# PSUM bank reassignment for edge weights and node-block transposes, with edge-weight products and attribute reloads issued further ahead in the later layers

A Trainium2 kernel in raw Bass, reviewed for correctness before it was run.

## The reference

~~~python
import numpy as np
import jax
import jax.numpy as jnp
def _softmax(x, axis=-1):
    return jax.nn.softmax(x, axis=axis)
def _gelu(x):
    return jax.nn.gelu(x, approximate=True)
def _silu(x):
    return jax.nn.silu(x)
def _sigmoid(x):
    return jax.nn.sigmoid(x)
def _layernorm(x, axis=-1, eps=1e-05):
    m = jnp.mean(x, axis=axis, keepdims=True)
    v = jnp.var(x, axis=axis, keepdims=True)
    return (x - m) / jnp.sqrt(v + eps)
def _scatter_add(tgt, idx, src, axis=0):
    return tgt.at[idx].add(src)
def _segment_sum(src, seg, n):
    return jax.ops.segment_sum(src, seg, n)
kernel_name = 'mk_gnn_resnorm_d1_gnn_r16_c835c6'
def setup_inputs(seed: int=0):
    np.random.seed(seed)
    _w = jnp.asarray
    def _rec_inputs():
        import jax
        import jax.numpy as jnp
        _gk = jax.random.key(seed)
        x = -0.0006008 + 1.001 * jax.random.normal(jax.random.fold_in(_gk, 1), (6250, 256), jnp.float32)
        src = jax.random.randint(jax.random.fold_in(_gk, 2), (100000,), 0, 6250, jnp.int32)
        dst = jnp.minimum((6250 * jax.random.uniform(jax.random.fold_in(_gk, 3), (100000,)) ** 2.0).astype(jnp.int32), 99999)
        _o = jnp.argsort(dst, stable=True)
        src = src[_o]
        dst = dst[_o]
        edge_attr_32 = 0.000398968 + 1.00027 * jax.random.normal(jax.random.fold_in(_gk, 11), (100000, 32), jnp.float32)
        edge_type_3 = jax.random.randint(jax.random.fold_in(_gk, 13), (100000,), 0, 3, jnp.int32)
        return (x, src, dst, edge_attr_32, edge_type_3)
    x, src, dst, edge_attr_32, edge_type_3 = _rec_inputs()
    def _L0_gnn_setup():
        import jax, jax.numpy as jnp
        import numpy as np
        N_NODES = 625
        N_EDGES = 10000
        D = 256
        NUM_REL = 3
        NUM_DISTS = 32
        N_LAYERS = 3
        def _gcn_forward(x, edge_index, edge_type, edge_attr, weights, roots, biases, edge_w, edge_b):
            n = x.shape[0]
            src, dst = (edge_index[0], edge_index[1])
            ew = edge_attr @ edge_w + edge_b
            rel_masks = [(edge_type == i).astype(x.dtype) for i in range(NUM_REL)]
            inv_cnt = [1.0 / jnp.maximum(jax.ops.segment_sum(m, dst, num_segments=n), 1.0) for m in rel_masks]
            for l in range(N_LAYERS):
                residual = x
                msg = jax.nn.relu(x[src] * ew)
                out = jnp.zeros((n, D), dtype=x.dtype)
                for i in range(NUM_REL):
                    h = jax.ops.segment_sum(msg * rel_masks[i][:, None], dst, num_segments=n)
                    h = h * inv_cnt[i][:, None]
                    out = out + h @ weights[l, i]
                out = out + x @ roots[l] + biases[l]
                x = residual + jax.nn.relu(out)
            return x
        key = jax.random.key(seed)
        ks = jax.random.split(key, 12)
        s = 1.0 / np.sqrt(D)
        inp = {'x': jax.random.normal(ks[0], (N_NODES, D), dtype=jnp.float32), 'edge_index': jax.random.randint(ks[1], (2, N_EDGES), 0, N_NODES, dtype=jnp.int32), 'edge_type': jax.random.randint(ks[2], (N_EDGES,), 0, NUM_REL, dtype=jnp.int32), 'edge_attr': jax.random.normal(ks[3], (N_EDGES, NUM_DISTS), dtype=jnp.float32), 'weights': jax.random.normal(ks[4], (N_LAYERS, NUM_REL, D, D), dtype=jnp.float32) * s, 'roots': jax.random.normal(ks[5], (N_LAYERS, D, D), dtype=jnp.float32) * s, 'biases': jax.random.normal(ks[6], (N_LAYERS, D), dtype=jnp.float32) * 0.01, 'edge_w': jax.random.normal(ks[7], (NUM_DISTS, D), dtype=jnp.float32) * (1.0 / np.sqrt(NUM_DISTS)), 'edge_b': jax.random.normal(ks[8], (D,), dtype=jnp.float32) * 0.01}
        return inp
    _L0_gnn_all = _L0_gnn_setup()
    _L0_gnn_in = {k: v for k, v in _L0_gnn_all.items() if k in ('weights', 'roots', 'biases', 'edge_w', 'edge_b')}
    del _L0_gnn_all
    return {'x': x, 'src': src, 'dst': dst, 'edge_attr_32': edge_attr_32, 'edge_type_3': edge_type_3, 'L0_gnn_weights': _L0_gnn_in['weights'], 'L0_gnn_roots': _L0_gnn_in['roots'], 'L0_gnn_biases': _L0_gnn_in['biases'], 'L0_gnn_edge_w': _L0_gnn_in['edge_w'], 'L0_gnn_edge_b': _L0_gnn_in['edge_b']}
def reference(x, src, dst, edge_attr_32, edge_type_3, L0_gnn_weights, L0_gnn_roots, L0_gnn_biases, L0_gnn_edge_w, L0_gnn_edge_b):
    import jax
    import jax.numpy as jnp
    def _L0_gnn_ref(x, edge_index, edge_type, edge_attr, weights, roots, biases, edge_w, edge_b):
        import jax, jax.numpy as jnp
        import numpy as np
        N_NODES = 625
        N_EDGES = 10000
        D = 256
        NUM_REL = 3
        NUM_DISTS = 32
        N_LAYERS = 3
        def _gcn_forward(x, edge_index, edge_type, edge_attr, weights, roots, biases, edge_w, edge_b):
            n = x.shape[0]
            src, dst = (edge_index[0], edge_index[1])
            ew = edge_attr @ edge_w + edge_b
            rel_masks = [(edge_type == i).astype(x.dtype) for i in range(NUM_REL)]
            inv_cnt = [1.0 / jnp.maximum(jax.ops.segment_sum(m, dst, num_segments=n), 1.0) for m in rel_masks]
            for l in range(N_LAYERS):
                residual = x
                msg = jax.nn.relu(x[src] * ew)
                out = jnp.zeros((n, D), dtype=x.dtype)
                for i in range(NUM_REL):
                    h = jax.ops.segment_sum(msg * rel_masks[i][:, None], dst, num_segments=n)
                    h = h * inv_cnt[i][:, None]
                    out = out + h @ weights[l, i]
                out = out + x @ roots[l] + biases[l]
                x = residual + jax.nn.relu(out)
            return x
        return _gcn_forward(x, edge_index, edge_type, edge_attr, weights, roots, biases, edge_w, edge_b)
    edge_index = jnp.stack([src, dst])
    x = _layernorm(x + _L0_gnn_ref(x, edge_index, edge_type_3, edge_attr_32, L0_gnn_weights, L0_gnn_roots, L0_gnn_biases, L0_gnn_edge_w, L0_gnn_edge_b), axis=-1)
    return x
_drawn_inputs = setup_inputs
def setup_inputs(seed=0):
    import zlib
    import numpy as np
    out = dict(_drawn_inputs(seed))
    spreads = {}
    factors = {'L0_gnn_biases': 8.0, 'L0_gnn_edge_b': 8.0}
    for name, (base, spread) in spreads.items():
        noise = np.random.default_rng([zlib.crc32(name.encode()), seed]).standard_normal(out[name].shape)
        drawn = base * np.exp(spread * noise) if base else spread * noise
        out[name] = jnp.asarray(drawn.astype(out[name].dtype))
    for name, factor in factors.items():
        out[name] = (out[name] * factor).astype(out[name].dtype)
    return out
~~~

## The kernel before

This version passed the check below.

Parts that the change does not touch are left out, as marked.

~~~python
import concourse.bass as bass
from concourse import mybir
from contextlib import ExitStack
def head_tile(g):
    return 4 * g + 2 if g < 195 else 0
def quad(j):
    return (j - 2) // 4 if j >= 2 else 195
def plan():
    rest = [g for g in range(195) if not 7 <= g < 22]
    order = [rest[i // 2] if i % 2 == 0 else rest[-1 - i // 2] for i in range(len(rest))]
    order += list(range(7, 22)) + [195]
    place = [4 * order.index(quad(j)) + j - head_tile(quad(j)) for j in range(782)]
    def tile(node, way):
        u = min(1.0, max(0.0, node / 6250.0)) ** 0.5
        return min(782.0, max(0.0, 781.25 * u + way * 6 * (100000 * u * (1 - u)) ** 0.5 / 128))
    spans = [(int(tile(128 * k - 32, -1)) if k else 0, min(782, int(tile(128 * (k + 1), 1)) + 1)) for k in range(49)]
    ready = sorted((max(place[a:b]) // 2 + 3, k) for k, (a, b) in enumerate(spans))
    starts, last = [], -4
    for i, (q, k) in enumerate(ready):
        q = max(q, last + 6)
        q += q % 2 if q < 390 else 0
        starts.append(q)
# ... lines 23 to 45 left out
def gnn_program(nc, x_in, src, dst, edge_attr, edge_type, weights, roots, biases, edge_w, edge_b,
                src_t, dst_t, typ_t, head, head7, head4, due, out):
    F32, F32R, BF16, I32 = mybir.dt.float32, mybir.dt.float32r, mybir.dt.bfloat16, mybir.dt.int32
    ALU = mybir.AluOpType
    ACT = mybir.ActivationFunctionType
    AX = mybir.AxisListType
    DVE = mybir.EngineType.DVE
    N, E, D, R, L = 6250, 100000, 256, 3, 3
    NT = 782
    LAST = E - 128 * (NT - 1)
    NP = NT // 2
    CH = 7
    CL = NT - 128 * (CH - 1)
    WN = 32
    WK = WN * R
    ACC = N * R + WK
    NB = 49
    NLAST = N - 128 * (NB - 1)
    NG = NQ = 196
    XR, SR, TR, AR = 12, 8, 3, 6
    XB, XT, TB = 4, 2, 4
    PAD = 1000000
    BR = 196
    HW = 12
    HIGH = -4096
    x1 = nc.dram_tensor("x1", (N, D), F32).ap()
    x2 = nc.dram_tensor("x2", (N, D), F32).ap()
    attr_t = nc.dram_tensor("attr_t", (NG, 64, 512), F32).ap()
    HR = 128 * R * NB
    sums = nc.dram_tensor("sums", (HR + 128, D), F32).ap()
    xs = [x_in, x1, x2, out]
    order, _, _, blocks, starts, first = plan()
    def rows(k):
        return 128 if blocks[k] < NB - 1 else NLAST
    def tiles_of(g):
        return 4 if g < NG - 1 else NT - 4 * (NG - 1)
    def ring(l, i, depth, per):
        n = l * per + i
        return n % depth, n // depth + 1
    ctx = ExitStack()
    with ctx:
        def sb(name, shape, dt=F32):
            return ctx.enter_context(nc.sbuf_tensor(name, shape, dt))
        def sem(name):
            return ctx.enter_context(nc.semaphore(name))
# ... lines 91 to 99 left out
        S = sb("S", [128, SR, WK])
        at = sb("at", [128, TR, 512], F32R)
        hs = sb("hs", [128, 3, 4, 64])
        W = sb("W", [128, 8, D])
# ... lines 104 to 120 left out
        eps = sb("eps", [128, 1])
        xblk = sb("xblk", [128, XB, D])
        xT = sb("xT", [128, XT, D])
        t = sb("t", [128, TB, D])
# ... lines 125 to 136 left out
        HZ = (128 * R * NB + 128) // 2 * D // 128
        reach = [min(p for p in range(NG) if first[order[p]] <= k < first[order[p]] + 4) for k in range(NB)]
        early = [k for k in range(NB) if reach[k] < 5]
        later = sorted((k for k in range(NB) if k not in early), key=lambda k: reach[k])
        clear_step = {}
        for i, k in enumerate(later):
            clear_step[max(1 + i, 2 * reach[k] - 12)] = k
        assert early == [0, 1, 2, 3] + list(range(early[4], NB)) and len(clear_step) == len(later)
        assert all(P0 >= 384 * 4 and P0 + 4 * NT + 2 * D <= 384 * early[4] for k in early)
        assert [clear_step[q] for q in sorted(clear_step)] == later
        assert all(q < 2 * reach[k] for q, k in clear_step.items())
        def cleared(q):
            return 2 + sum(2 * reach[k] <= q for k in later)
        def columns(k):
            return 384 * k, 384 * k + 384 if k < NB - 1 else ACC
        bank = [ctx.enter_context(nc.psum_tensor(f"bank{i}", [128, 512], F32)) for i in range(8)]
        pE = bank[0:2]
        pA = bank[2:4]
        pT = bank[4]
        pH = bank[5]
        steps_of = bank[5][:, 0:148]
        pD = bank[6:8]
        s_cst, s_id, s_zc, s_one, s_ez = (sem(n) for n in ("s_cst", "s_id", "s_zc", "s_one", "s_ez"))
        s_src, s_dst, s_typ, s_ew, s_due = (sem(n) for n in ("s_src", "s_dst", "s_typ", "s_eww", "s_due"))
        s_hd, s_br = sem("s_hd"), sem("s_br")
        s_pf, s_pt, s_pc, s_wsb = (sem(n) for n in ("s_pf", "s_pt", "s_pc", "s_wsb"))
        s_ch = sem("s_ch")
        s_z0 = sem("s_z0")
        s_flag = sem("s_flag")
        s_g = sems("s_g", XR)
        s_e, s_m, s_r, s_S, s_sc, s_acc = (sem(n) for n in ("s_e", "s_m", "s_r", "s_S", "s_sc", "s_acc"))
        s_an = sems("s_an", 3)
        s_hi, s_lo, s_tr, s_atc = sem("s_hi"), sem("s_lo"), sem("s_tr"), sem("s_atc")
        s_ao = sems("s_ao", TR)
        s_at = sems("s_at", TR)
        s_oh, s_ob, s_cn, s_cm, s_inv, s_df = (sem(n) for n in (
            "s_oh", "s_ob", "s_cn", "s_cm", "s_inv", "s_df"))
        s_w = sem("s_w")
        s_xl = sems("s_xl", XB)
        s_x0 = sems("s_x0", 2)
        s_xt, s_xc, s_d0, s_d1, s_f0, s_f1, s_nm, s_z = (sem(n) for n in (
            "s_xt", "s_xc", "s_d0", "s_d1", "s_f0", "s_f1", "s_nm", "s_z"))
        s_rd, s_ax = sem("s_rd"), sem("s_ax")
        s_dc = sems("s_dc", TB)
# ... lines 181 to 194 left out
        def attrs(g):
            return 16 * (g // 3 + 1) + (16 if g % 3 == short % 3 and g >= short else 0)
        def starting(q, lag):
            return [k for k in range(NB) if starts[k] + lag == q]
        def wide(l, k):
            return l == 0 and k < NB - 4 and starts[k + 1] - starts[k] >= 6
        def turn_step(k):
            return starts[k] - (2 if k < NB - 1 else 7)
        def mix_step(l, k, m):
            if m == 0 and k == NB - 1:
                return NP - 2
            return starts[k] + (2 * m if wide(l, k) else 1 + m)
        def products(k, m):
            b = pD[m // 2] if k < NB - 1 else (pT, pT, pE[0], pE[1])[m]
            return b[0:rows(k), 256 * (m % 2):256 * (m % 2) + 256]
        def acc_by(k):
            return min(NT, 2 * (starts[k] - 2))
        def slot(l, j):
            return 4 * ((l * NQ + j // 4) % (SR // 4)) + j % 4
        end = starts[-1] + 16
        G_x, G_sum = xg[:, 0, :], xg[:, 3, :]
        G_w, G_at = xg[0:33, 1, :], xg[0:33, 2, 0:128]
        G_eq, G_eqb, G_tri = xg[:, 4, 0:128], xg[:, 4, 128:256], xg[:, 5, 0:128]
        G_h = xg[:, 6:9, :]
        G_key, G_lo, G_hb, G_bef, G_ok, G_row, G_dump = (xg[:, 9, c:c + 1] for c in range(7))
        G_inv = xg[:, 9, 8:11]
        G_src, G_dst, G_node, G_hi, G_typ = (xg[:, 9, c:c + 1].bitcast(I32) for c in range(12, 17))
        G_one = xg[:, 5, 128:256].bitcast(BF16)[:, 0:147]
        G_an = hs[:, 0, 0, 0:32]
        G_T = t[:, 0:4, :].rearrange("p a (b c) -> p (a b) c", c=128)
        G_t, G_x0, G_xb = xT[:, 0, :], xT[:, 1, :], xblk[:, 0, :]
        G_pk, G_pc = bank[0][:, 256:384], pH[:, 0:147]
        def start_steps():
            return [
# ... lines 229 to 251 left out
        def edge_steps(l, n):
            steps = [
                ("load", lambda e, i: e.dma_start(G_an[0:n, :], edge_attr[bass.ds(i * 128, n), :])),
                ("pe", lambda e, i: e.transpose(pT[0:32, 0:128], G_an, ident[:, :])),
                ("act", lambda e, i: e.activation(G_at[0:32, :], pT[0:32, 0:128], ACT.Copy)),
                ("pe", lambda e, i: e.matmul(pE[0][:, 0:256], G_at, G_w, start=True, stop=True)),
                ("dve", lambda e, i: e.tensor_copy(G_src, col(idx, i))),
                ("dve", lambda e, i: e.tensor_copy(G_lo, col(lo, i))),
                ("load", lambda e, i: e.dma_start(G_node[0:n, :], dst[bass.ds(i * 128, n)]
                                                  .rearrange("(p a) -> p a", a=1))),
                ("load", lambda e, i: e.dma_start(G_typ[0:n, :], edge_type[bass.ds(i * 128, n)]
                                                  .rearrange("(p a) -> p a", a=1))),
                ("dve", lambda e, i: e.tensor_scalar(G_hi, G_node, 7, None, ALU.logical_shift_right)),
                ("dve", lambda e, i: e.scalar_tensor_tensor(G_hb, G_hi, 3.0, G_typ, ALU.mult, ALU.add)),
                (f"swdge{l}", lambda e, i: e.indirect_dma_start(
                    out=G_x, out_offset=None, in_=xs[l],
                    in_offset=bass.IndirectOffsetOnAxis(ap=G_src, axis=0))),
                ("dve", lambda e, i: e.tensor_tensor(G_x, G_x, pE[0][:, 0:256], ALU.mult)),
                ("act", lambda e, i: e.activation(G_x, G_x, ACT.Relu)),
                ("dve", lambda e, i: e.scalar_tensor_tensor(G_key, G_hb, 128.0, G_lo, ALU.mult, ALU.subtract)),
                ("dve", lambda e, i: e.tensor_scalar(G_key, G_key, 0.5, None, ALU.add)),
                ("pe", lambda e, i: e.matmul(G_pk, G_key.to_broadcast([128, 128]), ident[:, :],
                                             start=True, stop=True)),
                ("dve", lambda e, i: e.tensor_scalar(G_eq, G_pk, G_key, None, ALU.is_equal)),
                ("dve", lambda e, i: e.tensor_tensor(G_eqb, G_eq, G_tri, ALU.mult)),
                ("dve", lambda e, i: e.tensor_reduce(G_bef, G_eqb, AX.X, ALU.add)),
                ("dve", lambda e, i: e.tensor_scalar(G_ok, G_key, float(HR), None, ALU.is_lt)),
                ("dve", lambda e, i: e.scalar_tensor_tensor(G_ok, G_bef, 0.5, G_ok, ALU.is_lt, ALU.mult)),
                ("dve", lambda e, i: e.tensor_tensor(G_row, G_key, G_dump, ALU.subtract)),
# ... lines 281 to 285 left out
                (f"swdge{l}", lambda e, i: e.indirect_dma_start(
                    out=sums, out_offset=bass.IndirectOffsetOnAxis(ap=G_dst, axis=0), in_=G_sum, in_offset=None,
                    compute_op=ALU.add, oob_is_err=True)),
            ]
            if l == 0:
                steps += [
                    ("dve", lambda e, i: e.tensor_scalar(oh_a[:, 0, :], iota[:, 1:129], G_lo, 0.5, ALU.add,
                                                         ALU.is_equal)),
                    ("dve", lambda e, i: e.tensor_scalar(G_one, iota[:, 1:148], G_hb, None, ALU.is_equal)),
                    ("pe", lambda e, i: e.matmul(G_pc, oh_a[:, 0, :], G_one, start=True, stop=True)),
                    ("dve", lambda e, i: e.tensor_tensor(inv[:, :], inv[:, :], G_pc, ALU.add)),
# ... lines 297 to 351 left out
        def general(eng, name):
            done = dict.fromkeys(producers, 0)
            last = [None]
            def phase(steps, i0=0, times=1):
# ... lines 356 to 367 left out
                if producers[steps[0][0]][0] == name and last[0]:
                    eng.wait_ge(s_gen[last[0]], done[last[0]])
                if mine and times == 1:
                    issue(i0, 0)
# ... lines 372 to 377 left out
            if name == "sync":
                eng.wait_ge(s_z0, 2)
                eng.wait_ge(s_pc, 3)
                eng.wait_ge(s_atc, 1)
                for i in range(XR):
                    eng.wait_ge(s_g[i], 16)
# ... lines 384 to 410 left out
        def _(eng):
# ... lines 412 to 432 left out
            def keep_attr(g):
                w = 128 * tiles_of(g)
                eng.wait_ge(s_atc, g + 1)
                eng.dma_start(attr_t[g, :, 0:w], at[0:64, g % TR, 0:w].bitcast(F32)).then_inc(s_ao[g % TR], 16)
            def reload_attr(l, g):
                G = l * NG + g
                eng.wait_ge(s_e, l * NP + 2 * max(0, g - TR + 1))
                w = 128 * tiles_of(g)
                eng.dma_start(at[0:64, G % TR, 0:w].bitcast(F32), attr_t[g, :, 0:w]).then_inc(s_at[G % TR], 16)
            def load_x(l, k):
                K, n = NB * l + k, rows(k)
                if K >= XB:
                    eng.wait_ge(s_rd, K - XB + 1)
                eng.dma_start(xblk[0:n, K % XB, :], xs[l][128 * blocks[k]:128 * blocks[k] + n, :]).then_inc(s_xl[K % XB], 16)
            def load_x0(k):
                n = rows(k)
                if k >= 2:
                    eng.wait_ge(s_ax, k - 1)
                eng.dma_start(x0b[0:n, k % 2, :], x_in[128 * blocks[k]:128 * blocks[k] + n, :]).then_inc(s_x0[k % 2], 16)
            def store(l, k):
                K, n = NB * l + k, rows(k)
                if l < L - 1:
                    eng.wait_ge(s_rd, K + 1)
                else:
                    eng.wait_ge(s_no, k + 1)
                eng.dma_start(xs[l + 1][128 * blocks[k]:128 * blocks[k] + n, :], t[0:n, K % TB, :]).then_inc(s_xo[K % TB], 16)
            for g in range(3):
                load_attr(g)
            def fast():
                for l in range(L):
                    late = (13, 9, 15)[l]
                    for q in range(-4, end):
                        if l == 0 and q % 2 == 0:
                            if 3 <= q // 2 + 4 < NG:
                                load_attr(q // 2 + 4)
                            if 0 <= q // 2 < NG:
                                keep_attr(q // 2)
                        if l and q % 2 == 0 and q // 2 + 2 < NG:
                            reload_attr(l, q // 2 + 2)
                        if q == 0:
                            for i in range(TB if l else 0):
                                eng.wait_ge(s_xo[i], 16 * uses(l, i, TB, NB))
                            if l == 0:
                                load_weights(l)
                            for k in range(XB):
                                load_x(l, k)
                            if l == L - 1:
                                load_x0(0)
                                load_x0(1)
                        if q == 8 and l:
                            load_weights(l)
                        for k in starting(q, 8 if l else 12):
                            if k + XB < NB:
                                load_x(l, k + XB)
                        for k in starting(q, 9):
                            if l == L - 1 and k + 2 < NB:
                                load_x0(k + 2)
                        for k in starting(q, late):
                            store(l, k)
                    if l == 0:
                        for i in range(TR):
                            eng.wait_ge(s_ao[i], 16 * uses(1, i, TR, NG))
            both(eng, "sync", fast)
            for i in range(TB):
                eng.wait_ge(s_xo[i], 16 * uses(L, i, TB, NB))
        @block.gpsimd
        def _(eng):
# ... lines 500 to 516 left out
            def gather(l, j):
# ... lines 518 to 520 left out
                eng.indirect_dma_start(
                    out=xg[:, n % XR, :], out_offset=None, in_=xs[l],
                    in_offset=bass.IndirectOffsetOnAxis(ap=idx[:, tile(j):tile(j) + 1], axis=0)).then_inc(s_g[n % XR], 16)
            eng.wait_ge(s_src, 16)
# ... lines 525 to 535 left out
        def _(eng):
# ... lines 537 to 549 left out
            def attr_copy(g):
                w = 128 * tiles_of(g)
                eng.wait_ge(s_tr, g + 1)
                if g >= TR:
                    eng.wait_ge(s_e, 2 * (g - TR + 1))
                    eng.wait_ge(s_ao[g % TR], 16 * (g // TR))
                eng.activation(at[0:64, g % TR, 0:w], pT[0:64, 0:w], ACT.Copy).then_inc(s_atc, 1)
            eng.wait_ge(s_zc, 1)
            clear(0, 384 * 4)
# ... lines 559 to 561 left out
            def root(k):
                par, n = k % 2, rows(k)
                eng.wait_ge(s_st, k + 1)
                eng.activation(sd[0:n, par, :], mv[0:n, par, 1:2], ACT.Sqrt, bias=eps[0:n, :]).then_inc(s_sq, 1)
            def norm(k):
                K, par, n = NB * (L - 1) + k, k % 2, rows(k)
                eng.wait_ge(s_nm, k + 1)
                eng.activation(t[0:n, K % TB, :], t[0:n, K % TB, :], ACT.Identity, scale=rs[0:n, par, :],
                               bias=nm[0:n, par, :]).then_inc(s_no, 1)
            def fast():
                for l in range(L):
                    for q in range(-6, end):
                        Q = l * NP + q
                        if 0 <= q < NP:
                            eng.wait_ge(s_m, Q + 1)
                            v = xg[:, (2 * Q) % XR:(2 * Q) % XR + 2, :]
                            eng.activation(v, v, ACT.Relu).then_inc(s_r, 1)
                        if l == 0 and q % 2 == 0 and 1 <= (q + 2) // 2 < NG:
                            attr_copy((q + 2) // 2)
                        for k in [k for k in range(NB) if q == turn_step(k) + 1]:
                            K, n = NB * l + k, rows(k)
                            eng.wait_ge(s_xt, K + 1)
                            if K >= XT:
                                eng.wait_ge(s_d0, K - XT + 1)
                            eng.activation(xT[:, K % XT, :].rearrange("p (h n) -> p h n", h=2)[:, :, 0:n],
                                           pT[:, 0:256].rearrange("p (h n) -> p h n", h=2)[:, :, 0:n],
                                           ACT.Copy).then_inc(s_xc, 1)
                        if l == 0 and q % 2 == 0 and 1 <= (q + 6) // 2 < NG:
                            high((q + 6) // 2)
                        if l == 0 and 0 <= q + 1 < NP:
                            for j in (2 * q + 2, 2 * q + 3):
                                if j == 0:
                                    eng.wait_ge(s_pc, 2)
                                if j >= AR:
                                    eng.wait_ge(s_sc, j - AR + 1)
                                eng.activation(oh_a[:, j % AR, :], iota[:, 1:129], ACT.Sign,
                                               bias=lo[:, tile(j):tile(j) + 1]).then_inc(s_oh, 1)
                        if l == 0 and q in clear_step:
                            clear(*columns(clear_step[q]))
                        if l < L - 1:
# ... lines 602 to 607 left out
                            for k in starting(q, 11):
                                root(k)
                            for k in starting(q, 14):
                                norm(k)
            both(eng, "scalar", fast)
        @block.tensor
        def _(eng):
            eng.wait_ge(s_id, 2)
            eng.wait_ge(s_pf, 1)
            eng.wait_ge(s_cst, 2)
            eng.matmul(bank[1][0:1, 510:511], bad[:, 0:1], ones[:, :], start=True, stop=False)
            eng.matmul(bank[1][0:1, 510:511], bad[:, 1:2], ones[:, :], start=False, stop=True).then_inc(s_pt, 1)
            turned = [0]
            def attr_turn(g):
                eng.wait_ge(s_lo, g + 1)
                eng.wait_ge(s_atc, g)
                eng.wait_ge(s_xc, turned[0])
                for i in range(tiles_of(g)):
                    last = eng.transpose(pT[0:64, 128 * i:128 * i + 128], hs[:, g % 3, i, :], ident[:, :])
                last.then_inc(s_tr, 1)
            attr_turn(0)
            eng.wait_ge(s_wsb, 2)
            eng.wait_ge(s_one, 1)
            def edge_weights(l, q):
                Q = l * NP + q
                g = q // 2
                sl, times = ring(l, g, TR, NG)
                if q % 2 == 0:
                    if l == 0:
                        eng.wait_ge(s_atc, g + 1)
                    else:
                        eng.wait_ge(s_at[sl], 16 * (times - uses(1, sl, TR, NG)))
                if Q >= 2:
                    eng.wait_ge(s_m, Q - 1)
                if l and q == 0:
                    eng.wait_ge(s_f0, NB * l)
                    eng.wait_ge(s_f1, NB * l)
                for i in range(2):
                    c = 256 * (q % 2) + 128 * i
                    for p in range(2):
                        last = eng.matmul(pE[Q % 2][:, 256 * i:256 * i + 256], at[:, sl, c:c + 128],
                                          wsb[:, p, :], start=(p == 0), stop=(p == 1))
                last.then_inc(s_e, 1)
            def collect(l, q):
                V = l * NP + q
                eng.wait_ge(s_r, V + 1)
                if V >= 2:
                    eng.wait_ge(s_acc, 2 * (V - 1))
                eng.wait_ge(s_S, q // 2 + 1 + l * NQ)
                if l == 0:
                    eng.wait_ge(s_ob, q // 2 + 1)
                    eng.wait_ge(s_oh, 2 * V + 2)
                    for i in range(2):
                        eng.matmul(pA[V % 2][:, 384:384 + HW], oh_a[:, (2 * V + i) % AR, :],
                                   oh_b[:, slot(l, 2 * q + i), :], start=(i == 0), stop=(i == 1))
                for i in range(2):
                    n = 2 * V + i
                    for h in range(2):
                        last = eng.matmul(pA[V % 2][:, 192 * i + 96 * h:192 * i + 96 * h + 96],
                                          xg[:, n % XR, 128 * h:128 * h + 128], S[:, slot(l, 2 * q + i), :],
                                          start=True, stop=True)
                    last.then_inc(s_sc, 1)
            def count(k):
                V = starts[k]
                eng.wait_ge(s_acc, min(NT - 2, 2 * (V - 1)))
                if k == 0:
                    eng.wait_ge(s_df, 4)
                else:
                    eng.wait_ge(s_inv, 2 * k - 1)
                eng.wait_ge(s_cn, min(NP, starts[k] - 1))
                eng.matmul(pA[V % 2][:, 400:403], diff[:, :], cnt[:, 3 * blocks[k]:3 * blocks[k] + 3],
                           start=True, stop=True).then_inc(s_cm, 1)
            def turn_x(l, k):
                K, n = NB * l + k, rows(k)
                eng.wait_ge(s_xl[K % XB], 16 * (K // XB + 1))
                if K:
                    eng.wait_ge(s_xc, K)
                if l == 0:
                    eng.wait_ge(s_atc, min(NG, turn_step(k) // 2 + 2))
                    turned[0] += 1
                for h in range(2):
                    last = eng.transpose(pT[:, 128 * h:128 * h + n], xblk[0:n, K % XB, 128 * h:128 * h + 128],
                                         ident[0:n, 0:n])
                last.then_inc(s_xt, 1)
            def mix(l, k, m):
                K, n = NB * l + k, rows(k)
                o = products(k, m)
                if k == NB - 1 and m == 0:
                    eng.wait_ge(s_atc, NG)
                if k == NB - 1 and m == 2:
                    eng.wait_ge(s_m, (l + 1) * NP)
                if m == 0:
                    eng.wait_ge(s_xc, K + 1)
                if m == 0 and 0 < k < NB - 1:
                    eng.wait_ge(s_f0, K)
                if m == 0:
                    if k == 0:
                        eng.wait_ge(s_w, 80 * (l + 1))
                if m == 1:
                    eng.wait_ge(s_acc, l * NT + acc_by(k))
                if m == 2 and 0 < k < NB - 1:
                    eng.wait_ge(s_f1, K)
                for h in range(2):
                    r = m - 1
                    a = (acc[:, h, 384 * blocks[k] + r:384 * blocks[k] + r + 3 * (n - 1) + 1:3] if m
                         else xT[:, K % XT, 128 * h:128 * h + n])
                    last = eng.matmul(o, a, W[:, 2 * (r % 4) + h, :], start=(h == 0), stop=(h == 1))
                if m % 2:
                    last.then_inc(pair_done[m // 2], 1)
                elif k == NB - 1:
                    last.then_inc(s_d2 if m else s_dm, 1)
            pair_done = [s_d0, s_d1]
            def fast():
                for l in range(L):
                    for q in range(-3, end):
                        if 0 <= q + 1 < NP:
                            edge_weights(l, q + 1)
                        if l == 0:
                            for k in starting(q, 1):
                                count(k)
                        if 0 <= q - 1 < NP:
                            collect(l, q - 1)
                        for k in range(NB):
                            for m in range(R + 1):
                                if q == mix_step(l, k, m):
                                    mix(l, k, m)
                        if l == 0 and q % 2 and 1 <= (q + 3) // 2 < NG:
                            attr_turn((q + 3) // 2)
                        for k in range(NB):
                            if q == turn_step(k):
                                turn_x(l, k)
            both(eng, "tensor", fast)
        @block.vector
        def _(eng):
# ... lines 742 to 746 left out
            def split(g):
                raw, high = hs[:, g % 3, :, 32:64], hs[:, g % 3, :, 0:32]
                eng.wait_ge(s_hi, g + 1)
                eng.tensor_tensor(raw, raw, high, ALU.subtract).then_inc(s_lo, 1)
            eng.memset(at[64:128, :, :].bitcast(F32), 1.0).then_inc(s_one, 1)
            link(eng.memset(cnt[:, :], 0.0))
            eng.wait_ge(s_dst, 16)
            eng.wait_ge(s_hd, 16)
            link(eng.tensor_tensor(p_off, p_dst, p_head, ALU.subtract))
            link(eng.scalar_tensor_tensor(p_out, p_off, float(1 - WN), p_off, ALU.add, ALU.mult))
            link(eng.tensor_reduce(bad[:, 0:1], p_out[:, 0:NT - 1], AX.X, ALU.max))
            link(eng.tensor_tensor(bad[0:LAST, 0:1], bad[0:LAST, 0:1], p_out[0:LAST, NT - 1:NT], ALU.max))
            link(eng.tensor_scalar(bad[:, 0:1], bad[:, 0:1], 0.0, None, ALU.is_gt))
            eng.wait_ge(s_due, 32)
            link(eng.tensor_tensor(duet[:, 0, :], base[:, :], duet[:, 0, :], ALU.is_lt))
# ... lines 762 to 773 left out
            eng.wait_ge(s_br, 16)
            eng.tensor_scalar(brow[:, :], brow[:, :], 3.0, None, ALU.mult).then_inc(s_flag, 1)
            eng.wait_ge(s_pt, 1)
            eng.tensor_copy(flag[:, :], bank[1][0:1, 510:511]).then_inc(s_flag, 1)
            link(eng.tensor_scalar(lo[:, :].bitcast(I32), p_dst, 127, None, ALU.bitwise_and))
            eng.tensor_scalar(lo[:, :], lo[:, :].bitcast(I32), -1.0, 0.5, ALU.mult, ALU.add).then_inc(s_pc, 1)
            link(eng.tensor_copy(steps_of, iota[:, :]))
            link(eng.tensor_scalar(p_dst, p_dst, 7, None, ALU.logical_shift_right))
            eng.scalar_tensor_tensor(hb[:, :], p_dst, 3.0, p_typ, ALU.mult, ALU.add).then_inc(s_pc, 1)
            eng.wait_ge(s_pc, 3)
            eng.wait_ge(s_wsb, 2)
            def selectors(l, q):
                j, w = 2 * q, min(4, NT - 2 * q)
                c = tile(j)
                at4 = slot(l, j)
# ... lines 789 to 799 left out
            def add_sums(l, q, i):
                V = l * NP + q
                n = 2 * V + i
                if l == 0 and i == 0 and (q == 0 or cleared(q) > cleared(q - 1)):
                    eng.wait_ge(s_z0, cleared(q))
                eng.wait_ge(s_sc, 2 * V + 2)
# ... lines 806 to 810 left out
            def block_ops(l, k):
# ... lines 812 to 831 left out
                def mean0():
                    wait_own()
                    if k == NB - 1:
                        eng.wait_ge(s_d0, K + 1)
                    eng.wait_ge(s_inv, 2 * min(K + 1, NB))
                    mean(0).then_inc(s_f0, 1)
                def mean1():
                    eng.wait_ge(s_f0, K + 1)
                    if k < NB - 1:
                        eng.wait_ge(s_d1, K + 1)
# ... lines 842 to 849 left out
                def residual():
                    eng.wait_ge(s_f1, K + 1)
                    if l == L - 1 and k == NB - 1:
                        eng.wait_ge(s_ax, k + 1)
                    eng.scalar_tensor_tensor(tt, tt, 0.0, xblk[0:n, K % XB, :], ALU.max, ALU.add).then_inc(s_rd, 1)
                def add_x():
                    eng.wait_ge(s_rd, K + 1)
                    eng.wait_ge(s_x0[k % 2], 16 * (k // 2 + 1))
                    eng.tensor_tensor(tt, tt, x0b[0:n, k % 2, :], ALU.add).then_inc(s_ax, 1)
                def join():
                    eng.wait_ge(s_xc, K + 1)
                    eng.wait_ge(s_x0[k % 2], 16 * (k // 2 + 1))
                    v = xblk[0:n, K % XB, :]
                    eng.tensor_tensor(v, v, x0b[0:n, k % 2, :], ALU.add).then_inc(s_ax, 1)
                def stats():
# ... lines 865 to 886 left out
                ops = [first, mean0, mean1, mean2, residual]
                if k == NB - 1 and l < L - 1:
                    return [first], [mean0, mean1, mean2, residual]
                if k == NB - 1:
# ... lines 891 to 894 left out
            def add_counts(q):
                f = 3 * first[quad(tile(2 * q))]
                if q == NP - 1:
                    eng.wait_ge(s_sc, NT)
                eng.wait_ge(s_cn, q)
# ... lines 900 to 902 left out
            def count_ops(k, i):
                v = inv[:, 3 * blocks[k]:3 * blocks[k] + 3]
                if i == 0:
                    eng.wait_ge(s_cm, k + 1)
                    eng.tensor_scalar(v, pA[starts[k] % 2][:, 400:403], 1.0, None, ALU.max).then_inc(s_inv, 1)
                else:
                    eng.wait_ge(s_inv, 2 * k + 1)
# ... lines 910 to 912 left out
            def fast():
                for l in range(L):
                    todo = {}
                    for q in range(-6, end):
                        Q = l * NP + q
                        if 0 <= q < NP and q % 2 == 0:
                            w, c = min(4, NT - 2 * q), tile(2 * q)
                            row, c = 32 * ((c + 2) // BR), (c + 2) % BR
                            _, vals = nc.values_load_multi_w_load_instructions(
                                brow[row:row + 1, c:c + w], engines=[DVE], min_val=0, max_val=R * (N - 1),
                                skip_runtime_bounds_check_because="three times a node's number")
                            bases.update({2 * q + i: v for i, v in enumerate(vals)})
                        if 0 <= q < NP:
                            for i in range(2):
                                n = 2 * Q + i
                                eng.wait_ge(s_g[n % XR], 16 * (n // XR + 1))
                            eng.wait_ge(s_e, Q + 1)
                            v = xg[:, (2 * Q) % XR:(2 * Q) % XR + 2, :]
                            eng.tensor_tensor(v, v, pE[Q % 2][:, :].rearrange("p (i d) -> p i d", i=2),
                                              ALU.mult).then_inc(s_m, 1)
                        if q == 2 and l:
                            eng.wait_ge(s_z, NB * l)
                        if q == NP:
                            assert not todo
                            early_ops, final_ops = block_ops(l, NB - 1)
                            for f in early_ops:
                                f()
                        if q == NP + 1 and l == 0:
                            add_counts(q - 2)
                        if 0 <= q - 2 < NP:
                            add_sums(l, q - 2, 0)
                        if 0 <= q < NP and q % 2 == 0:
                            selectors(l, q)
                        if l == 0 and q % 2 and 1 <= (q + 6) // 2 < NG:
                            split((q + 6) // 2)
                        for k in list(todo):
# ... lines 949 to 951 left out
                        for k in range(NB):
                            if q == starts[k] + 2 and k < NB - 1:
                                todo[k] = block_ops(l, k)
                        if l == 0:
                            for i, lag in ((0, 2), (1, 3)):
                                for k in starting(q, lag):
                                    if k < NB - 1:
                                        count_ops(k, i)
                            if 0 <= q - 2 < NP - 1:
                                add_counts(q - 2)
                        if 0 <= q - 2 < NP:
                            add_sums(l, q - 2, 1)
                        if q == NP + 1:
                            if l == 0:
                                count_ops(NB - 1, 0)
# ... lines 967 to 970 left out
_INS = ["x", "src", "dst", "edge_attr_32", "edge_type_3", "L0_gnn_weights", "L0_gnn_roots", "L0_gnn_biases",
        "L0_gnn_edge_w", "L0_gnn_edge_b"]
def kernel(**inputs):
# ... lines 974 to 979 left out
    for name in _INS:
        a = _np.ascontiguousarray(inputs[name])
        arrays[f"in_{name}_dram"] = a
        args.append(nc.dram_tensor(f"in_{name}_dram", a.shape, _mybir.dt.from_np(a.dtype), kind="ExternalInput").ap())
    def given(name, a):
        a = _np.ascontiguousarray(a)
        arrays[f"in_{name}_dram"] = a
        args.append(nc.dram_tensor(f"in_{name}_dram", a.shape, _mybir.dt.from_np(a.dtype), kind="ExternalInput").ap())
    def turned(a, pad):
        a = _np.ascontiguousarray(a)
        full = _np.full((128 * 782,), pad, a.dtype)
# ... lines 991 to 993 left out
    head[0, 0:782] = _np.ascontiguousarray(inputs["dst"])[0::128]
    given("src_t", turned(inputs["src"], 0))
    given("dst_t", turned(inputs["dst"], 1000000))
    given("typ_t", turned(inputs["edge_type_3"], 0))
    given("head", head)
    given("head7", head.reshape(7, 128).T)
    given("head4", _np.repeat(_np.concatenate([head[0, 894:896], head[0, 0:782]]).reshape(4, 196), 32, axis=0))
    given("due", block_limits())
    out = nc.dram_tensor("out_0_dram", (6250, 256), _mybir.dt.float32, kind="ExternalOutput").ap()
# ... lines 1003 to 1006 left out
~~~

## The change

In layers 1 and 2 the edge-weight products rotate over three PSUM banks (`pE[0]`, `pE[1]`, `pT`) instead of two, so TensorE can run two steps ahead of VectorE's multiply. To free `pT`, the node-block transposes and the last block's first product move to `pX`, the unused upper half of bank 5. SyncE reloads the kept edge attributes one group earlier to feed the longer lead. Layer 0 keeps two edge-weight banks, because `pT` still serves the attribute transposes there.

~~~diff
--- before.py
+++ after.py
@@ -154,8 +154,9 @@
         pA = bank[2:4]
         pT = bank[4]
         pH = bank[5]
         steps_of = bank[5][:, 0:148]
+        pX = bank[5][:, 256:512]
         pD = bank[6:8]
         s_cst, s_id, s_zc, s_one, s_ez = (sem(n) for n in ("s_cst", "s_id", "s_zc", "s_one", "s_ez"))
         s_src, s_dst, s_typ, s_ew, s_due = (sem(n) for n in ("s_src", "s_dst", "s_typ", "s_eww", "s_due"))
         s_hd, s_br = sem("s_hd"), sem("s_br")
@@ -204,10 +205,14 @@
             if m == 0 and k == NB - 1:
                 return NP - 2
             return starts[k] + (2 * m if wide(l, k) else 1 + m)
         def products(k, m):
-            b = pD[m // 2] if k < NB - 1 else (pT, pT, pE[0], pE[1])[m]
+            if k == NB - 1 and m == 0:
+                return pX[0:rows(k), :]
+            b = pD[m // 2] if k < NB - 1 else (None, pT, pE[0], pE[1])[m]
             return b[0:rows(k), 256 * (m % 2):256 * (m % 2) + 256]
+        def weights_bank(l, q):
+            return (pE[0], pE[1], pT)[q % 3] if l else pE[q % 2]
         def acc_by(k):
             return min(NT, 2 * (starts[k] - 2))
         def slot(l, j):
             return 4 * ((l * NQ + j // 4) % (SR // 4)) + j % 4
@@ -460,16 +465,16 @@
                 load_attr(g)
             def fast():
                 for l in range(L):
                     late = (13, 9, 15)[l]
-                    for q in range(-4, end):
-                        if l == 0 and q % 2 == 0:
+                    for q in range(-6, end):
+                        if l == 0 and q % 2 == 0 and q >= -4:
                             if 3 <= q // 2 + 4 < NG:
                                 load_attr(q // 2 + 4)
                             if 0 <= q // 2 < NG:
                                 keep_attr(q // 2)
-                        if l and q % 2 == 0 and q // 2 + 2 < NG:
-                            reload_attr(l, q // 2 + 2)
+                        if l and q % 2 == 0 and q // 2 + 3 < NG:
+                            reload_attr(l, q // 2 + 3)
                         if q == 0:
                             for i in range(TB if l else 0):
                                 eng.wait_ge(s_xo[i], 16 * uses(l, i, TB, NB))
                             if l == 0:
@@ -583,9 +588,9 @@
                             eng.wait_ge(s_xt, K + 1)
                             if K >= XT:
                                 eng.wait_ge(s_d0, K - XT + 1)
                             eng.activation(xT[:, K % XT, :].rearrange("p (h n) -> p h n", h=2)[:, :, 0:n],
-                                           pT[:, 0:256].rearrange("p (h n) -> p h n", h=2)[:, :, 0:n],
+                                           pX.rearrange("p (h n) -> p h n", h=2)[:, :, 0:n],
                                            ACT.Copy).then_inc(s_xc, 1)
                         if l == 0 and q % 2 == 0 and 1 <= (q + 6) // 2 < NG:
                             high((q + 6) // 2)
                         if l == 0 and 0 <= q + 1 < NP:
@@ -616,13 +621,11 @@
             eng.wait_ge(s_pf, 1)
             eng.wait_ge(s_cst, 2)
             eng.matmul(bank[1][0:1, 510:511], bad[:, 0:1], ones[:, :], start=True, stop=False)
             eng.matmul(bank[1][0:1, 510:511], bad[:, 1:2], ones[:, :], start=False, stop=True).then_inc(s_pt, 1)
-            turned = [0]
             def attr_turn(g):
                 eng.wait_ge(s_lo, g + 1)
                 eng.wait_ge(s_atc, g)
-                eng.wait_ge(s_xc, turned[0])
                 for i in range(tiles_of(g)):
                     last = eng.transpose(pT[0:64, 128 * i:128 * i + 128], hs[:, g % 3, i, :], ident[:, :])
                 last.then_inc(s_tr, 1)
             attr_turn(0)
@@ -636,17 +639,19 @@
                     if l == 0:
                         eng.wait_ge(s_atc, g + 1)
                     else:
                         eng.wait_ge(s_at[sl], 16 * (times - uses(1, sl, TR, NG)))
-                if Q >= 2:
-                    eng.wait_ge(s_m, Q - 1)
+                if l:
+                    eng.wait_ge(s_m, max(l * NP, Q - 2))
+                elif q >= 2:
+                    eng.wait_ge(s_m, q - 1)
                 if l and q == 0:
                     eng.wait_ge(s_f0, NB * l)
                     eng.wait_ge(s_f1, NB * l)
                 for i in range(2):
                     c = 256 * (q % 2) + 128 * i
                     for p in range(2):
-                        last = eng.matmul(pE[Q % 2][:, 256 * i:256 * i + 256], at[:, sl, c:c + 128],
+                        last = eng.matmul(weights_bank(l, q)[:, 256 * i:256 * i + 256], at[:, sl, c:c + 128],
                                           wsb[:, p, :], start=(p == 0), stop=(p == 1))
                 last.then_inc(s_e, 1)
             def collect(l, q):
                 V = l * NP + q
@@ -681,20 +686,21 @@
                 K, n = NB * l + k, rows(k)
                 eng.wait_ge(s_xl[K % XB], 16 * (K // XB + 1))
                 if K:
                     eng.wait_ge(s_xc, K)
-                if l == 0:
-                    eng.wait_ge(s_atc, min(NG, turn_step(k) // 2 + 2))
-                    turned[0] += 1
+                if l and k == 0:
+                    eng.wait_ge(s_f0, K)
                 for h in range(2):
-                    last = eng.transpose(pT[:, 128 * h:128 * h + n], xblk[0:n, K % XB, 128 * h:128 * h + 128],
+                    last = eng.transpose(pX[:, 128 * h:128 * h + n], xblk[0:n, K % XB, 128 * h:128 * h + 128],
                                          ident[0:n, 0:n])
                 last.then_inc(s_xt, 1)
             def mix(l, k, m):
                 K, n = NB * l + k, rows(k)
                 o = products(k, m)
-                if k == NB - 1 and m == 0:
+                if k == NB - 1 and m == 1 and l == 0:
                     eng.wait_ge(s_atc, NG)
+                if k == NB - 1 and m == 1 and l:
+                    eng.wait_ge(s_m, (l + 1) * NP - 1)
                 if k == NB - 1 and m == 2:
                     eng.wait_ge(s_m, (l + 1) * NP)
                 if m == 0:
                     eng.wait_ge(s_xc, K + 1)
@@ -718,11 +724,12 @@
                     last.then_inc(s_d2 if m else s_dm, 1)
             pair_done = [s_d0, s_d1]
             def fast():
                 for l in range(L):
+                    ahead = 2 if l else 1
                     for q in range(-3, end):
-                        if 0 <= q + 1 < NP:
-                            edge_weights(l, q + 1)
+                        if 0 <= q + ahead < NP:
+                            edge_weights(l, q + ahead)
                         if l == 0:
                             for k in starting(q, 1):
                                 count(k)
                         if 0 <= q - 1 < NP:
@@ -927,9 +934,9 @@
                                 n = 2 * Q + i
                                 eng.wait_ge(s_g[n % XR], 16 * (n // XR + 1))
                             eng.wait_ge(s_e, Q + 1)
                             v = xg[:, (2 * Q) % XR:(2 * Q) % XR + 2, :]
-                            eng.tensor_tensor(v, v, pE[Q % 2][:, :].rearrange("p (i d) -> p i d", i=2),
+                            eng.tensor_tensor(v, v, weights_bank(l, q)[:, :].rearrange("p (i d) -> p i d", i=2),
                                               ALU.mult).then_inc(s_m, 1)
                         if q == 2 and l:
                             eng.wait_ge(s_z, NB * l)
                         if q == NP:
~~~

## The check

The check is the build for the chip, then a run in the instruction-level simulator with its race detector on. The run must end, and the outputs must be finite and agree with the reference within bounds. The ways it can end:

A. it passes
B. a data race: two accesses to the same memory (SBUF, PSUM or DRAM) that nothing orders, a PSUM bank conflict among them
C. a semaphore race: a wait that different increments can meet, or an increment or clear that is not ordered with a wait and can change what the wait sees
D. deadlock or hang: instructions wait on each other for ever, whether the build finds the cycle, the simulator stops, or the run times out
E. NaN or inf turns up in an output or on the way
F. wrong values: finite, but they differ from the reference by more than the check allows
G. a read of memory that was never written or still holds another tile's data, or an access out of bounds
H. the build refuses the kernel: no space, an operand or instruction that the hardware rules do not allow, or a check of the builder such as low-precision accumulation
I. the chip stops the program with an error

## The review, before the run

**Bank 5, now shared (least trusted).** `steps_of = bank[5][:, 0:148]` is the step table that VectorE fills once with `tensor_copy(steps_of, iota[:, :])`. The body of `selectors` is not shown. Its place right after that copy, and the table's width, indicate that it reads `steps_of` on every even step of every layer.

Before the change, no visible fast-path code touched bank 5 from another engine. The new `pX = bank[5][:, 256:512]` makes TensorE write it in `turn_x` and in the last block's `mix(l, k, 0)`, and ScalarE read it in the `xT` copy. The columns are disjoint, but the bank and all four quadrants are the same. The Trainium skill's PSUM page says that two engines must be kept apart by bank and quadrant, not by address.

What orders them, with T = `turn_step(k)`:
- `turn_x` waits on `s_xl`, on `s_xc` (ScalarE) and, for k = 0 in later layers, on `s_f0`.
- Earlier in the same TensorE step, `edge_weights` proves only that multiply T-1 is done (`s_m` at `l*NP + T`).
- `collect(l, T-1)` needs `s_S` only for the group of step T-1.
- `starts` is even below 390, so T is even for those blocks, and VectorE runs `selectors(l, T)` in that same step. No wait puts that read before or after the transposes.

The first block shows it. Block 48 needs quads 192 to 194. Quad 192 sits at order index 5, so its last place is 23, the start is 23//2+3 = 14, and T = 12. `selectors(0, 12)` and `turn_x(0, 0)` are unordered. The last block's m = 0 product at step 389 against `selectors(l, 390)` is the same case.

Elsewhere the old code keeps whole banks exclusive. `add_sums` waits `2*V + 2`, both tiles, even for i = 0. `pair_done` signals one bank at a time. The new sharing breaks that discipline.

**Three-bank rotation: safe.** Step q reuses the bank of q-3, whose multiply gives `s_m = l*NP + q-2`, exactly `Q - 2`. At layer entry `max(l*NP, ...)`, `s_f0` and `s_f1` cover the previous layer's last block. VectorE and TensorE use the same `weights_bank(l, q)`.

**Last block's products: safe.** The last use of `pT` is q = 389, and m = 1 waits `(l+1)*NP - 1`, which covers it. The last `pE[0]` use is q = 390, and m = 2 waits `(l+1)*NP`. In layer 0, m = 1 waits `s_atc` at NG.

**`pX` against itself: safe.** `s_xc` at K orders each transpose after the previous copy. The m = 0 product waits `s_xc` at K+1. The next layer's first `turn_x` waits `s_f0`, which follows VectorE's read of that product. Dropping `turned` is right, since `attr_turn` no longer shares `pT` with block transposes.

**Attribute reloads: safe.** Group g overwrites the slot of g-3 and waits `s_e >= l*NP + 2*(g-2)`, the completion of that group. Starting at q = -6 gives g = 0, so the `s_at` counts are unchanged. Layer 0's new first steps are guarded by `q >= -4`.

**Deadlock: none found.** At q = 0, SyncE now waits for `edge_weights(l, 1)` before `load_x`. TensorE issues that at step -1, before its first `turn_x` at step 12. At q = 8, SyncE waits for `edge_weights(l, 9)`, issued at TensorE step 7, before `load_weights`. In these layers the first `mix` that needs weights is at step 15.

**Shapes and numerics: safe.** `pX` is 256 fp32 columns, enough for two 128-column transposes or one product. Start flags clear written-bits, not the data of `steps_of`. The arithmetic is unchanged.

The remaining doubt is whether `selectors` reads `steps_of`, and whether the detector judges disjoint columns by bank.

A 13%, B 77%, C 1%, D 3%, E 1%, F 2%, G 1%, H 1%, I 1%.
Forecast: B.

## The result

The version failed with a data race.

~~~text
PsumBankConflict: PSUM bank conflict (core 0): DVE READ(bank5) and the earlier PE WRITE(bank5) both use PSUM bank 5, partitions 0-31, and nothing orders them: the earlier instruction is PE instruction #164 and engine DVE is only synchronized with PE instructions through #148. Two engines may not access one 2048-byte PSUM bank within the same 32-partition quadrant at the same time, reads included and whether or not their bytes overlap (here partitions 0-127 on PE and 0-127 on DVE): the bank is one single-ported RAM per partition and the hardware does not arbitrate. On trn2 the NEFF runs to completion and NRT reports TRAINIUM_NC_ERROR_TYPE_PSUM_COLLISION (NRT_EXEC_COMPLETED_WITH_ERR, code 1004), a colliding read can return corrupted data and a colliding Activation or DVE write is mostly dropped; measured for every pairing of a PE write, an Activation read or write and a DVE read or write in one block, clean across quadrants and across banks. Order the two with a semaphore wait, or put them on different banks. (neuron-cc's scheduler fences such pairs, in a pass concourse does not run; Tile serializes the accesses to each PSUM bank.)
Prior Instruction I-18854 :  PE Matmult out=[dt.float32@bank5_set+384:[[512, 128], [1, 106]]] in=[dt.float32@ident_set:[[128, 106], [1, 106]], dt.float32@xblk_set+128:[[1024, 106], [1, 128]]] start_tensor_calc=True stop_tensor_calc=True is_transpose=True tile_size=(128, 128) tile_position=(0, 0)  update:S[s_xt]++1
Current Instruction I-39288 : DVE TensorTensor wait:S[s_sc]>=20 out=[dt.float32@S_set:[[768, 128], [1, 384]]] in=[dt.float32@bank5_set+1:[[512, 128], [0, 4], [1, 96]], dt.bfloat16@kr_set+14:[[782, 128], [1, 4], [0, 96]]] op=AluOpType.is_equal  update:S[s_S]++1
~~~

## The repair

A later version passed the same check. Against the failing version:

~~~diff
--- before.py
+++ after.py
@@ -149,20 +149,20 @@
             return 2 + sum(2 * reach[k] <= q for k in later)
         def columns(k):
             return 384 * k, 384 * k + 384 if k < NB - 1 else ACC
         bank = [ctx.enter_context(nc.psum_tensor(f"bank{i}", [128, 512], F32)) for i in range(8)]
         pE = bank[0:2]
         pA = bank[2:4]
         pT = bank[4]
         pH = bank[5]
         steps_of = bank[5][:, 0:148]
-        pX = bank[5][:, 256:512]
         pD = bank[6:8]
+        pX = pD[0][:, 0:256]
         s_cst, s_id, s_zc, s_one, s_ez = (sem(n) for n in ("s_cst", "s_id", "s_zc", "s_one", "s_ez"))
         s_src, s_dst, s_typ, s_ew, s_due = (sem(n) for n in ("s_src", "s_dst", "s_typ", "s_eww", "s_due"))
         s_hd, s_br = sem("s_hd"), sem("s_br")
         s_pf, s_pt, s_pc, s_wsb = (sem(n) for n in ("s_pf", "s_pt", "s_pc", "s_wsb"))
         s_ch = sem("s_ch")
         s_z0 = sem("s_z0")
         s_flag = sem("s_flag")
         s_g = sems("s_g", XR)
         s_e, s_m, s_r, s_S, s_sc, s_acc = (sem(n) for n in ("s_e", "s_m", "s_r", "s_S", "s_sc", "s_acc"))
@@ -200,21 +200,19 @@
         def wide(l, k):
             return l == 0 and k < NB - 4 and starts[k + 1] - starts[k] >= 6
         def turn_step(k):
             return starts[k] - (2 if k < NB - 1 else 7)
         def mix_step(l, k, m):
             if m == 0 and k == NB - 1:
                 return NP - 2
             return starts[k] + (2 * m if wide(l, k) else 1 + m)
         def products(k, m):
-            if k == NB - 1 and m == 0:
-                return pX[0:rows(k), :]
-            b = pD[m // 2] if k < NB - 1 else (None, pT, pE[0], pE[1])[m]
+            b = pD[m // 2] if k < NB - 1 else (pD[0], pD[1], pE[0], pE[1])[m]
             return b[0:rows(k), 256 * (m % 2):256 * (m % 2) + 256]
         def weights_bank(l, q):
             return (pE[0], pE[1], pT)[q % 3] if l else pE[q % 2]
         def acc_by(k):
             return min(NT, 2 * (starts[k] - 2))
         def slot(l, j):
             return 4 * ((l * NQ + j // 4) % (SR // 4)) + j % 4
         end = starts[-1] + 16
         G_x, G_sum = xg[:, 0, :], xg[:, 3, :]
@@ -681,37 +679,32 @@
                     eng.wait_ge(s_inv, 2 * k - 1)
                 eng.wait_ge(s_cn, min(NP, starts[k] - 1))
                 eng.matmul(pA[V % 2][:, 400:403], diff[:, :], cnt[:, 3 * blocks[k]:3 * blocks[k] + 3],
                            start=True, stop=True).then_inc(s_cm, 1)
             def turn_x(l, k):
                 K, n = NB * l + k, rows(k)
                 eng.wait_ge(s_xl[K % XB], 16 * (K // XB + 1))
                 if K:
                     eng.wait_ge(s_xc, K)
-                if l and k == 0:
                     eng.wait_ge(s_f0, K)
                 for h in range(2):
                     last = eng.transpose(pX[:, 128 * h:128 * h + n], xblk[0:n, K % XB, 128 * h:128 * h + 128],
                                          ident[0:n, 0:n])
                 last.then_inc(s_xt, 1)
             def mix(l, k, m):
                 K, n = NB * l + k, rows(k)
                 o = products(k, m)
-                if k == NB - 1 and m == 1 and l == 0:
-                    eng.wait_ge(s_atc, NG)
-                if k == NB - 1 and m == 1 and l:
-                    eng.wait_ge(s_m, (l + 1) * NP - 1)
+                if k == NB - 1 and m == 1:
+                    eng.wait_ge(s_f1, K)
                 if k == NB - 1 and m == 2:
                     eng.wait_ge(s_m, (l + 1) * NP)
                 if m == 0:
                     eng.wait_ge(s_xc, K + 1)
-                if m == 0 and 0 < k < NB - 1:
-                    eng.wait_ge(s_f0, K)
                 if m == 0:
                     if k == 0:
                         eng.wait_ge(s_w, 80 * (l + 1))
                 if m == 1:
                     eng.wait_ge(s_acc, l * NT + acc_by(k))
                 if m == 2 and 0 < k < NB - 1:
                     eng.wait_ge(s_f1, K)
                 for h in range(2):
                     r = m - 1
~~~

## Which parts matter

Each of these was run through the same check:

- the repair without its part at lines 209 to 211 (from `if k == NB - 1 and m == 0:`) of the failing version: passed the check
- the repair without its part at lines 699 to 702 (from `if k == NB - 1 and m == 1 and l == 0:`) of the failing version: passed the check
- the repair without its part at lines 707 to 708 (from `if m == 0 and 0 < k < NB - 1:`) of the failing version: passed the check
- only the part of the repair at lines 158 to 160 (from `pX = bank[5][:, 256:512]`) of the failing version: failed with a data race, as before
- only the part of the repair at lines 209 to 211 (from `if k == NB - 1 and m == 0:`) of the failing version: failed with a data race, as before
- only the part of the repair at lines 690 to 690 (from `if l and k == 0:`) of the failing version: failed with a data race, as before

## Why

The failing version puts a second use into bank 5. `steps_of = bank[5][:, 0:148]` holds a step table that VectorE fills once and then reads throughout. `pX = bank[5][:, 256:512]` makes TensorE write the same bank in `turn_x`. The columns are disjoint, but the bank and the quadrants are the same.

The message can be tied to exact trips.

**The write.** The input starts at `xblk_set+128`, so K % 4 = 0 and h = 1. Its 106 rows are `NLAST`, so it is block 48. Block 48 needs tiles 771 to 781, whose last place is 23 (quad 192 at order index 5). It is therefore ready first, at 23//2+3 = 14. It is k = 0 in layer 0, and `turn_step` gives 12.

**The read.** It takes `bank5_set+1`, which is `steps_of`, and compares it with `kr_set+14`. Tile 14 is `head_tile(3)`. Quad 3 stands at order index 6, so j = 24 and q = 12. This is `selectors(0, 12)`.

**What is ordered:**
- Before its `turn_x` at step 12, TensorE has waited for `s_m` at 12, through `edge_weights(0, 13)`.
- It has also waited for `s_S` at 11//2+1 = 6, through `collect(0, 11)`. That covers selector groups 0 to 5. The read belongs to group 6.
- Before `selectors(0, 12)`, VectorE has waited for `s_sc` at 22, through `add_sums(0, 10, 0)`. That covers TensorE through `collect(0, 10)`.

After `collect(0, 10)`, TensorE issues 4 transposes in `attr_turn(7)`, 4 products in `edge_weights(0, 13)`, 6 matmuls in `collect(0, 11)` and 2 transposes in `turn_x`. That is 16 instructions, exactly the step from #148 to #164. Neither engine has waited for the other's access.

**What removes it.** Two parts of the repair work together.
- `pX = pD[0][:, 0:256]` moves the transposes to bank 6, away from the table.
- `eng.wait_ge(s_f0, K)` in `turn_x` now runs for every K above 0. It holds the transposes until VectorE's `mean0` of the previous block has signalled `s_f0`. Without it, block K's transposes could overwrite or collide with products of block K-1 that are still being read.

Bank 6 then passes in turn from TensorE to ScalarE (`s_xt`), back to TensorE (`s_xc` at K+1 before the m = 0 product), on to VectorE (`s_d0`; the last block's m = 0 product signals `s_dm` instead), and back (`s_f0`). This is a cure: the shared access is gone and the new owner is fenced.

Either part alone still failed with a data race. The move alone lacks the `s_f0` wait before `turn_x`; the wait alone leaves the table shared. The messages of those runs are not printed. The two parts together without the rest were not run.

**What has no part in it.** Each of the other three parts could be left out.
- The rewrite of `products`: with the new `pX`, the old m = 0 form names the same columns of `pD[0]`, and leaving m = 1 in `pT` also passed.
- The changed wait before the last block's m = 1: that product already waits for `s_acc` at `l*NT + 782`, because `starts[48]` is at least 393 and `acc_by` is then 782. By `assert not todo`, VectorE issues the earlier blocks' operations before its final sums.
- The removed `s_f0` wait in `mix`: it became redundant once `turn_x` waited for it.

The three-bank rotation and the longer lead stay in the passing version, so they are not the fault.

The evidence does not settle whether the last block's m = 0 product in `pX` would also have been reported, because the run stopped at the first conflict.

## On a chip

It could do harm on a chip. The Trainium skill's PSUM page reports that a TensorE write overlapping a VectorE read in one bank and quadrant raises a collision error, even at disjoint columns, and that the read mostly gets wrong data, which here would spoil the selector matrix `S`. Whether the two accesses overlap in time in this kernel is not shown.

## The review in hindsight

The forecast was B, and the run confirmed the pair it named: "`selectors(0, 12)` and `turn_x(0, 0)` are unordered." Two steps decided it. The first was treating bank 5 as one resource in spite of the disjoint columns. The second was working out `turn_step(0) = 12` and comparing it with the waits TensorE had passed: `s_S` covers only the group of step T-1, while VectorE runs the next group's selectors in step T.

The claim that `selectors` reads `steps_of` was inferred, because the body is left out, and the review listed that as part of its remaining doubt. The tool's read of `bank5_set+1` confirms it.

The analysis gave only TensorE's side in numbers. VectorE's side, `s_sc` at 22 from `add_sums(0, 10, 0)`, would have completed the proof and also accounts for #148.

Of the parts it called safe, the three-bank rotation, with its longer lead, and the attribute reloads remain in the version that passed. Its second example, the last block's m = 0 product against `selectors(l, 390)`, follows from the same reasoning but was not run.

## What to carry to other kernels

When a change puts new work into the unused columns of a PSUM bank, list every engine that touches any column of that bank, including tables written once and read for the whole run. On trn2 those engines need a wait between them per bank and quadrant, whether or not the bytes overlap. When the work is then moved to another bank, carry over that bank's reader fence: here the move without the `s_f0` wait still raced, and so did the wait without the move.
